# Batch 1 preparation for the self-attention layer (normalise, transpose, Q/K/V projections) rescheduled from ahead of that attention to underneath its first steps

A Trainium2 kernel in raw Bass, reviewed for correctness before it was run.

## The reference

~~~python
import numpy as np
import jax
import jax.numpy as jnp
def _softmax(x, axis=-1):
    return jax.nn.softmax(x, axis=axis)
def _gelu(x):
    return jax.nn.gelu(x, approximate=True)
def _silu(x):
    return jax.nn.silu(x)
def _sigmoid(x):
    return jax.nn.sigmoid(x)
def _layernorm(x, axis=-1, eps=1e-05):
    m = jnp.mean(x, axis=axis, keepdims=True)
    v = jnp.var(x, axis=axis, keepdims=True)
    return (x - m) / jnp.sqrt(v + eps)
def _scatter_add(tgt, idx, src, axis=0):
    return tgt.at[idx].add(src)
def _segment_sum(src, seg, n):
    return jax.ops.segment_sum(src, seg, n)
kernel_name = 'mk_xattn_seq_d2_seqx_r4_a4f9e6'
def setup_inputs(seed: int=0):
    np.random.seed(seed)
    _w = jnp.asarray
    def _rec_inputs():
        import jax
        import jax.numpy as jnp
        _rk = jax.random.key(seed)
        x = -0.0002928 + 1 * jax.random.normal(jax.random.fold_in(_rk, 1), (2, 1024, 256), jnp.float32)
        _lenS = 1024 - jax.random.randint(jax.random.fold_in(_rk, 7), (2,), 0, max(1, 1024 // 4) + 1, jnp.int32)
        _lenS2 = 77 - jax.random.randint(jax.random.fold_in(_rk, 8), (2,), 0, max(1, 77 // 4) + 1, jnp.int32)
        _ctx_1024P = jax.random.normal(jax.random.fold_in(_rk, 11), (2, 16, 256), jnp.float32)
        _ctx_1024c = jax.random.dirichlet(jax.random.fold_in(_rk, 511), 0.3 * jnp.ones((16,), jnp.float32), (2, 77))
        _ctx_1024t = jnp.einsum('bsk,bkd->bsd', _ctx_1024c, _ctx_1024P)
        _ctx_1024t = _ctx_1024t * jax.lax.rsqrt(jnp.mean(jnp.square(_ctx_1024t)) + 1e-12) * 0.953939
        ctx_1024 = -1.39393e-06 + 0.999914 * (_ctx_1024t + 0.3 * jax.random.normal(jax.random.fold_in(_rk, 611), (2, 77, 256), jnp.float32))
        return (x, ctx_1024)
    x, ctx_1024 = _rec_inputs()
    def _L0_xattn_setup():
        import jax, jax.numpy as jnp
        import numpy as np
        B, S, D, H = (2, 512, 256, 16)
        DH = D // H
        def _split_heads(x):
            bsz, slen, _ = x.shape
            return x.reshape(bsz, slen, H, DH).transpose(2, 0, 1, 3)
        key = jax.random.key(seed)
        ks = jax.random.split(key, 9)
        def rn(k, shape, scale=1.0):
            return jax.random.normal(k, shape, dtype=jnp.float32) * scale
        w_scale = 1.0 / np.sqrt(D)
        return {'queries': rn(ks[0], (B, S, D)), 'keys': rn(ks[1], (B, S, D)), 'values': rn(ks[2], (B, S, D)), 'Wq': rn(ks[3], (D, D), w_scale), 'bq': rn(ks[4], (D,), w_scale), 'Wk': rn(ks[5], (D, D), w_scale), 'bk': rn(ks[6], (D,), w_scale), 'Wv': rn(ks[7], (D, D), w_scale), 'bv': rn(ks[8], (D,), w_scale)}
    _L0_xattn_all = _L0_xattn_setup()
    _L0_xattn_in = {k: v for k, v in _L0_xattn_all.items() if k in ('Wq', 'bq', 'Wk', 'bk', 'Wv', 'bv')}
    del _L0_xattn_all
    def _L1_xattn_setup():
        import jax, jax.numpy as jnp
        import numpy as np
        D = 256
        H = 16
        HD = D // H
        DFF = 1024
        B, Q, S = (4, 64, 2048)
        EPS = 1e-05
        def layernorm(x, g, b):
            mu = jnp.mean(x, axis=-1, keepdims=True)
            var = jnp.mean(jnp.square(x - mu), axis=-1, keepdims=True)
            return (x - mu) * jax.lax.rsqrt(var + EPS) * g + b
        def split_heads(x):
            b, t, _ = x.shape
            return x.reshape(b, t, H, HD).transpose(0, 2, 1, 3)
        def merge_heads(x):
            b, h, t, hd = x.shape
            return x.transpose(0, 2, 1, 3).reshape(b, t, h * hd)
        def attention(q, k, v):
            scale = 1.0 / jnp.sqrt(jnp.asarray(HD, q.dtype))
            scores = jnp.einsum('bhqd,bhkd->bhqk', q, k) * scale
            attn = jax.nn.softmax(scores, axis=-1)
            return jnp.einsum('bhqk,bhkd->bhqd', attn, v)
        key = jax.random.key(seed)
        ks = jax.random.split(key, 12)
        s = 0.02
        rn = lambda k, shp: jax.random.normal(k, shp, dtype=jnp.float32) * s
        return {'queries': jax.random.normal(ks[0], (B, Q, D), dtype=jnp.float32), 'context': jax.random.normal(ks[1], (B, S, D), dtype=jnp.float32), 'sa_in_w': rn(ks[2], (3 * D, D)), 'sa_in_b': jnp.zeros((3 * D,), jnp.float32), 'sa_out_w': rn(ks[3], (D, D)), 'sa_out_b': jnp.zeros((D,), jnp.float32), 'ln1_g': jnp.ones((D,), jnp.float32), 'ln1_b': jnp.zeros((D,), jnp.float32), 'cq_w': rn(ks[4], (D, D)), 'cq_b': jnp.zeros((D,), jnp.float32), 'ck_w': rn(ks[5], (D, D)), 'ck_b': jnp.zeros((D,), jnp.float32), 'cv_w': rn(ks[6], (D, D)), 'cv_b': jnp.zeros((D,), jnp.float32), 'co_w': rn(ks[7], (D, D)), 'co_b': jnp.zeros((D,), jnp.float32), 'ln2_g': jnp.ones((D,), jnp.float32), 'ln2_b': jnp.zeros((D,), jnp.float32), 'w1': rn(ks[8], (DFF, D)), 'b1': jnp.zeros((DFF,), jnp.float32), 'w2': rn(ks[9], (D, DFF)), 'b2': jnp.zeros((D,), jnp.float32), 'ln3_g': jnp.ones((D,), jnp.float32), 'ln3_b': jnp.zeros((D,), jnp.float32)}
    _L1_xattn_all = _L1_xattn_setup()
    _L1_xattn_in = {k: v for k, v in _L1_xattn_all.items() if k in ('sa_in_w', 'sa_in_b', 'sa_out_w', 'sa_out_b', 'ln1_g', 'ln1_b', 'cq_w', 'cq_b', 'ck_w', 'ck_b', 'cv_w', 'cv_b', 'co_w', 'co_b', 'ln2_g', 'ln2_b', 'w1', 'b1', 'w2', 'b2', 'ln3_g', 'ln3_b')}
    del _L1_xattn_all
    return {'x': x, 'ctx_1024': ctx_1024, 'L0_xattn_Wq': _L0_xattn_in['Wq'], 'L0_xattn_bq': _L0_xattn_in['bq'], 'L0_xattn_Wk': _L0_xattn_in['Wk'], 'L0_xattn_bk': _L0_xattn_in['bk'], 'L0_xattn_Wv': _L0_xattn_in['Wv'], 'L0_xattn_bv': _L0_xattn_in['bv'], 'L1_xattn_sa_in_w': _L1_xattn_in['sa_in_w'], 'L1_xattn_sa_in_b': _L1_xattn_in['sa_in_b'], 'L1_xattn_sa_out_w': _L1_xattn_in['sa_out_w'], 'L1_xattn_sa_out_b': _L1_xattn_in['sa_out_b'], 'L1_xattn_ln1_g': _L1_xattn_in['ln1_g'], 'L1_xattn_ln1_b': _L1_xattn_in['ln1_b'], 'L1_xattn_cq_w': _L1_xattn_in['cq_w'], 'L1_xattn_cq_b': _L1_xattn_in['cq_b'], 'L1_xattn_ck_w': _L1_xattn_in['ck_w'], 'L1_xattn_ck_b': _L1_xattn_in['ck_b'], 'L1_xattn_cv_w': _L1_xattn_in['cv_w'], 'L1_xattn_cv_b': _L1_xattn_in['cv_b'], 'L1_xattn_co_w': _L1_xattn_in['co_w'], 'L1_xattn_co_b': _L1_xattn_in['co_b'], 'L1_xattn_ln2_g': _L1_xattn_in['ln2_g'], 'L1_xattn_ln2_b': _L1_xattn_in['ln2_b'], 'L1_xattn_w1': _L1_xattn_in['w1'], 'L1_xattn_b1': _L1_xattn_in['b1'], 'L1_xattn_w2': _L1_xattn_in['w2'], 'L1_xattn_b2': _L1_xattn_in['b2'], 'L1_xattn_ln3_g': _L1_xattn_in['ln3_g'], 'L1_xattn_ln3_b': _L1_xattn_in['ln3_b']}
def reference(x, ctx_1024, L0_xattn_Wq, L0_xattn_bq, L0_xattn_Wk, L0_xattn_bk, L0_xattn_Wv, L0_xattn_bv, L1_xattn_sa_in_w, L1_xattn_sa_in_b, L1_xattn_sa_out_w, L1_xattn_sa_out_b, L1_xattn_ln1_g, L1_xattn_ln1_b, L1_xattn_cq_w, L1_xattn_cq_b, L1_xattn_ck_w, L1_xattn_ck_b, L1_xattn_cv_w, L1_xattn_cv_b, L1_xattn_co_w, L1_xattn_co_b, L1_xattn_ln2_g, L1_xattn_ln2_b, L1_xattn_w1, L1_xattn_b1, L1_xattn_w2, L1_xattn_b2, L1_xattn_ln3_g, L1_xattn_ln3_b):
    import jax
    import jax.numpy as jnp
    def _L0_xattn_ref(queries, keys, values, Wq, bq, Wk, bk, Wv, bv):
        import jax, jax.numpy as jnp
        import numpy as np
        B, S, D, H = (2, 512, 256, 16)
        DH = D // H
        def _split_heads(x):
            bsz, slen, _ = x.shape
            return x.reshape(bsz, slen, H, DH).transpose(2, 0, 1, 3)
        Q = queries @ Wq + bq
        K = keys @ Wk + bk
        V = values @ Wv + bv
        Qh = _split_heads(Q)
        Kh = _split_heads(K)
        Vh = _split_heads(V)
        scale = 1.0 / jnp.sqrt(jnp.asarray(DH, dtype=Qh.dtype))
        scores = jnp.einsum('hbqd,hbkd->hbqk', Qh, Kh) * scale
        attn = jax.nn.softmax(scores, axis=-1)
        out = jnp.einsum('hbqk,hbkd->hbqd', attn, Vh)
        out = out.transpose(1, 2, 0, 3).reshape(queries.shape[0], queries.shape[1], D)
        return out + queries
    def _L1_xattn_ref(queries, context, sa_in_w, sa_in_b, sa_out_w, sa_out_b, ln1_g, ln1_b, cq_w, cq_b, ck_w, ck_b, cv_w, cv_b, co_w, co_b, ln2_g, ln2_b, w1, b1, w2, b2, ln3_g, ln3_b):
        import jax, jax.numpy as jnp
        import numpy as np
        D = 256
        H = 16
        HD = D // H
        DFF = 1024
        B, Q, S = (4, 64, 2048)
        EPS = 1e-05
        def layernorm(x, g, b):
            mu = jnp.mean(x, axis=-1, keepdims=True)
            var = jnp.mean(jnp.square(x - mu), axis=-1, keepdims=True)
            return (x - mu) * jax.lax.rsqrt(var + EPS) * g + b
        def split_heads(x):
            b, t, _ = x.shape
            return x.reshape(b, t, H, HD).transpose(0, 2, 1, 3)
        def merge_heads(x):
            b, h, t, hd = x.shape
            return x.transpose(0, 2, 1, 3).reshape(b, t, h * hd)
        def attention(q, k, v):
            scale = 1.0 / jnp.sqrt(jnp.asarray(HD, q.dtype))
            scores = jnp.einsum('bhqd,bhkd->bhqk', q, k) * scale
            attn = jax.nn.softmax(scores, axis=-1)
            return jnp.einsum('bhqk,bhkd->bhqd', attn, v)
        qn = layernorm(queries, ln1_g, ln1_b)
        qkv = qn @ sa_in_w.T + sa_in_b
        q, k, v = jnp.split(qkv, 3, axis=-1)
        sa = merge_heads(attention(split_heads(q), split_heads(k), split_heads(v)))
        sa = sa @ sa_out_w.T + sa_out_b
        x = queries + sa
        xn = layernorm(x, ln2_g, ln2_b)
        cq = split_heads(xn @ cq_w.T + cq_b)
        ck = split_heads(context @ ck_w.T + ck_b)
        cv = split_heads(context @ cv_w.T + cv_b)
        ca = merge_heads(attention(cq, ck, cv))
        ca = ca @ co_w.T + co_b
        x = x + ca
        xn = layernorm(x, ln3_g, ln3_b)
        h = jax.nn.gelu(xn @ w1.T + b1, approximate=False)
        x = x + (h @ w2.T + b2)
        return x
    x = _L0_xattn_ref(x, ctx_1024, ctx_1024, L0_xattn_Wq, L0_xattn_bq, L0_xattn_Wk, L0_xattn_bk, L0_xattn_Wv, L0_xattn_bv)
    x = _L1_xattn_ref(x, ctx_1024, L1_xattn_sa_in_w, L1_xattn_sa_in_b, L1_xattn_sa_out_w, L1_xattn_sa_out_b, L1_xattn_ln1_g, L1_xattn_ln1_b, L1_xattn_cq_w, L1_xattn_cq_b, L1_xattn_ck_w, L1_xattn_ck_b, L1_xattn_cv_w, L1_xattn_cv_b, L1_xattn_co_w, L1_xattn_co_b, L1_xattn_ln2_g, L1_xattn_ln2_b, L1_xattn_w1, L1_xattn_b1, L1_xattn_w2, L1_xattn_b2, L1_xattn_ln3_g, L1_xattn_ln3_b)
    return x
_drawn_inputs = setup_inputs
def setup_inputs(seed=0):
    import zlib
    import numpy as np
    out = dict(_drawn_inputs(seed))
    spreads = {'L1_xattn_sa_in_b': (0.0, 0.28),
     'L1_xattn_sa_out_b': (0.0, 0.1),
     'L1_xattn_ln1_g': (1.0, 0.6),
     'L1_xattn_ln1_b': (0.0, 0.8),
     'L1_xattn_cq_b': (0.0, 0.8),
     'L1_xattn_ck_b': (0.0, 0.8),
     'L1_xattn_cv_b': (0.0, 0.292),
     'L1_xattn_co_b': (0.0, 0.1),
     'L1_xattn_ln2_g': (1.0, 0.6),
     'L1_xattn_ln2_b': (0.0, 0.8),
     'L1_xattn_b1': (0.0, 0.281),
     'L1_xattn_b2': (0.0, 0.1),
     'L1_xattn_ln3_g': (1.0, 0.6),
     'L1_xattn_ln3_b': (0.0, 0.8)}
    factors = {'L0_xattn_bq': 4.17, 'L0_xattn_bk': 8.0, 'L1_xattn_cq_w': 8.0, 'L1_xattn_ck_w': 8.0}
    for name, (base, spread) in spreads.items():
        noise = np.random.default_rng([zlib.crc32(name.encode()), seed]).standard_normal(out[name].shape)
        drawn = base * np.exp(spread * noise) if base else spread * noise
        out[name] = jnp.asarray(drawn.astype(out[name].dtype))
    for name, factor in factors.items():
        out[name] = (out[name] * factor).astype(out[name].dtype)
    return out
~~~

## The kernel before

This version passed the check below.

Parts that the change does not touch are left out, as marked.

~~~python
import itertools
import concourse.bass as bass
from concourse import mybir
from contextlib import ExitStack
FP32 = mybir.dt.float32
F32R = mybir.dt.float32r
ALU = mybir.AluOpType
ACT = mybir.ActivationFunctionType
AX = mybir.AxisListType
BATCH, SEQ, DIM = 2, 1024, 256
HEADS = 16
HD = DIM // HEADS
CTX = 77
TOK = BATCH * SEQ
FF = 1024
EPS = 1e-5
SCALE = HD ** -0.5
P = 128
KC = DIM // P
NT = TOK // P
BLK = 512
NB = TOK // BLK
TPB = BLK // P
QUAD = 4
NG = BATCH * HEADS // QUAD
HALVES = SEQ // BLK
NQ = NG * HALVES
PARTS = 2
PAIR = QUAD // 2
NHEAD = P // HD
CTXP = CTX + 1
HALF = P // 2
K_BANDS, Q_BANDS = (0, 0, 1), (0, 1, 0)
SROWS = len(K_BANDS) * HD
MROWS = SROWS + PARTS
SB = 4
SIDES = 2
C_BQ0, C_BK0, C_SAQ, C_SAK, C_CQ, C_CK, C_G1, C_B1, C_G2, C_B2, C_G3, C_B3, C_F1 = range(0, 26, 2)
B_V0, B_VS, B_SO, B_CV, B_CO, B_F2 = range(6)
PER = {"proj_q0": 2, "proj_k0": 2, "proj_kc": 2, "vals_c": 4, "t_ln1": 2, "proj_q1": 2,
       "proj_k1": 2, "vals_s": 4, "t_a1": 2, "out_1": 4, "t_ln2": 2, "proj_q2": 2,
       "t_a2": 2, "out_2": 4, "t_ln3": 2, "up": 8, "down": 4}
def block_of(stage, tb, first=0, count=None):
    return [(stage, tb, i) for i in range(first, first + (count or PER[stage]))]
def chunks(i, *stages, tb):
    return [(stage, tb, i) for stage in stages]
def one_in_two(first, work):
    return {first + 2 * n: [w] for n, w in enumerate(work)}
UNDER_A0 = {
    **{n: [("load", n)] for n in range(NB)},
    8: [("load", 4), ("load", 5)],
    9: [("x1", 0)],
    10: [("norm", 0, 0), ("x1", 1), ("load", 6), ("load", 7)],
    11: [("norm", 0, 1)] + block_of("t_ln1", 0),
    12: block_of("proj_q1", 0) + block_of("t_ln1", 1),
    13: block_of("proj_k1", 0) + [("pads", "a1")],
    14: block_of("proj_q1", 1),
    15: block_of("proj_k1", 1),
}
UNDER_A1 = {
    **one_in_two(67, block_of("t_a1", 0) + block_of("out_1", 0) + [("stats", 1, 0)]
                 + block_of("t_a1", 1) + [("norm", 1, 0)] + block_of("out_1", 1) + [("stats", 1, 1)]
                 + block_of("t_ln2", 0) + [("norm", 1, 1)] + chunks(0, "proj_q2", tb=0) + block_of("t_ln2", 1)
                 + chunks(0, "proj_q2", tb=1) + chunks(1, "proj_q2", tb=0) + chunks(1, "proj_q2", tb=1)),
    98: [("keys", "a2")],
    114: [("values", "a2", 0)],
    115: [("stack", "a2", 0)],
    118: [("stack", "a2", 1), ("pads", "a2")],
    119: [("max", "a2", 0)],
    120: [("max", "a2", 1)],
    121: [("max", "a2", 2)],
    122: [("rows", "a2", 0), ("max", "a2", 3)],
    123: block_of("t_a1", 2) + [("max", "a2", 4)],
    124: [("rows", "a2", 1), ("max", "a2", 5)] + block_of("out_1", 2, 0, 1),
    125: block_of("out_1", 2, 1, 2),
    126: block_of("out_1", 2, 3, 1) + [("stats", 1, 2)],
    127: [("norm", 1, 2), ("stack", "a2", 2)],
    128: [("stack", "a2", 3)],
    130: block_of("t_ln2", 2),
}
UNDER_A2 = {
    0: block_of("t_a1", 3) + block_of("out_1", 3) + [("stats", 1, 3)],
    1: chunks(0, "proj_q2", tb=2) + [("norm", 1, 3)],
    2: block_of("t_ln2", 3) + chunks(0, "proj_q2", tb=3),
    3: chunks(1, "proj_q2", tb=2) + chunks(1, "proj_q2", tb=3),
    9: block_of("t_a2", 0),
    10: block_of("t_a2", 1) + block_of("out_2", 0, 0, 2),
    11: block_of("out_2", 0, 2, 2) + [("stats", 2, 0)] + block_of("out_2", 1, 0, 2),
    12: block_of("out_2", 1, 2, 2) + [("stats", 2, 1)],
    13: [("norm", 2, 0)],
    14: [("norm", 2, 1)] + block_of("t_ln3", 0),
    15: block_of("t_ln3", 1),
}
CHORES = ("x1", "stats", "norm", "load", "keys", "stack", "pads", "values")
class Attention:
    def __init__(self, index, key_tiles, keys, lead, rows_ahead, rows_at, buffers, under):
        self.name = f"a{index}"
        self.kt = key_tiles
        self.keys = keys
        self.steps = NQ * key_tiles
        self.last = self.steps + 3
        self.whole = key_tiles > 1
        self.units = TPB * PAIR * (SEQ // BLK) if self.whole else TPB // 2
        self.lead = lead
        self.rows_ahead = rows_ahead
        self.rows_at = rows_at
        self.buffers = buffers
        self.under = under
        self.before = [("max", self.name, u) for u in range(lead)]
        for q in range(rows_ahead):
            self.before.insert(min((q + 1) * self.units + (4 if self.whole else 1), lead) + q, ("rows", self.name, q))
        self.q0, self.g0, self.t0 = index * NQ, index * NG, 0
    def units_of(self, t):
        n = self.units // self.kt
        return range(self.lead + t * n, min(self.lead + (t + 1) * n, NQ * self.units))
    def side(self, t):
        q, kt = divmod(t, self.kt)
        n = self.units // self.kt
        work = [((i + 1) * QUAD // n - 1, ("max", self.name, u)) for i, u in enumerate(self.units_of(t))]
        if kt == self.rows_at and q + self.rows_ahead < NQ:
            work.append((2, ("rows", self.name, q + self.rows_ahead)))
        if t >= 2 and (t - 2) % self.kt == self.kt - 1 and (t - 2) // self.kt < NQ:
            work.append((3, ("out", self.name, (t - 2) // self.kt)))
        more = [w for w in self.under.get(t, []) if w[0] not in CHORES]
        work += [(min(i, QUAD - 1) if len(more) > 1 else 2, w) for i, w in enumerate(more)]
        return sorted(work, key=lambda w: w[0])
    def stacks_at(self, t):
        at = {g: HALVES * self.kt * (g - self.buffers + 1) for g in range(self.buffers, NG)}
        for k in range(NQ // BATCH * self.kt):
            for w in self.products(k):
                for g in range(QUAD + 2 * w[2], QUAD + 2 * w[2] + 2) if w[0][:5] == "proj_" else []:
                    at[g] = max(at[g], k)
        return [g for g, k in at.items() if t == k]
    def products(self, t):
        return [w for w in self.under.get(t, []) if w[0] in PER]
    def chores(self, t):
        return [w for w in self.under.get(t, []) if w[0] in CHORES]
A0 = Attention(0, 1, CTX, lead=6, rows_ahead=2, rows_at=0, buffers=4, under=UNDER_A0)
A1 = Attention(1, SEQ // P, P, lead=26, rows_ahead=1, rows_at=4, buffers=3, under=UNDER_A1)
A2 = Attention(2, 1, CTX, lead=6, rows_ahead=2, rows_at=0, buffers=4, under=UNDER_A2)
A1.t0 = A0.steps
A2.t0 = A0.steps + A1.steps
ATT = {att.name: att for att in (A0, A1, A2)}
AFTER_GROUP = {("a1", 0): (A0, 5), ("a1", 1): (A0, 6), ("a1", 2): (A0, 7), ("a2", "keys"): (A0, 7),
               ("a2", 0): (A1, 5), ("a2", 1): (A1, 6), ("a2", 2): (A1, 6), ("a2", 3): (A1, 7)}
BEFORE_A0 = [("proj_k0", 0), ("proj_q0", 0), ("keys", "a0"), ("proj_q0", 1), ("stack", "a0", 0), ("vals_c", 0),
             ("values", "a0", 0), ("stack", "a0", 1), ("proj_q0", 2), ("stack", "a0", 2), ("proj_q0", 3),
             ("side", A0, 0, len(A0.before)), ("stack", "a0", 3)]
BEFORE_A1 = [("stack", "a1", 0), ("vals_s", 0), ("x1", 2), ("vals_s", 1), ("x1", 3), ("norm", 0, 2), ("side", A1, 0, 2), ("t_ln1", 2),
             ("norm", 0, 3), ("side", A1, 2, 4), ("t_ln1", 3)]
SPREAD = [(stage, tb, i, 1) for stage, tb in (("proj_q1", 2), ("proj_k1", 2), ("proj_q1", 3), ("proj_k1", 3))
          for i in range(KC)]
BEFORE_A1 += [w for i, chunk in enumerate(SPREAD) for w in (("side", A1, 2 * i + 4, 2 * i + 6), chunk)]
BEFORE_A1 += [("values", "a1", 0), ("side", A1, 2 * len(SPREAD) + 4, len(A1.before)), ("stack", "a1", 1),
              ("vals_s", 2), ("vals_s", 3), ("proj_kc", 0), ("stack", "a1", 2)]
BEFORE_A2 = []
AFTER_A2 = [("t_a2", 2), ("t_a2", 3), ("up", 0), ("out_2", 2), ("out_2", 3), ("norm", 2, 2), ("norm", 2, 3),
            ("up", 1), ("down", 0), ("t_ln3", 2), ("t_ln3", 3), ("up", 2), ("down", 1), ("up", 3),
            ("down", 2), ("down", 3)]
PLAN = [(BEFORE_A0, A0), (BEFORE_A1, A1), (BEFORE_A2, A2), (AFTER_A2, None)]
def last_half(tb):
    return (tb // HALVES) * (NQ // BATCH) + (QUAD - 1) * HALVES + tb % HALVES
def xattn_kernel(nc, xT_d, x_d, cT_d, ident_d, cols_d, rows_d, wq0, wk0, wv0, sa_w, so_w,
                 cqw, ckw, cvw, cow, w1, w2, out):
    q_rows = nc.dram_tensor("q_rows", [3, BATCH * HEADS, SROWS, SEQ], FP32).ap()
    k_rows = nc.dram_tensor("k_rows", [BATCH * HEADS, SROWS, SEQ], FP32).ap()
    c_rows = nc.dram_tensor("c_rows", [2, HEADS, SROWS, BATCH * CTXP], FP32).ap()
    ctx = ExitStack()
    with ctx:
        def sb(name, shape, dt=FP32):
            return ctx.enter_context(nc.sbuf_tensor(name, shape, dt))
        def sem(name):
            return ctx.enter_context(nc.semaphore(name))
        fm = sb("fm", [P, KC, TOK])
        X = sb("X", [P, NT, DIM])
        A = sb("A", [P, NT, DIM])
        V = sb("V", [P, NG, SEQ // P, QUAD * HD])
        w_1 = V[:, 0:NG // 2].rearrange("p a b c -> p (a b c)").rearrange("p (k f) -> p k f", k=KC)
        w_2 = V[:, NG // 2:NG].rearrange("p a b c -> p (a b c)").rearrange("p (k f) -> p k f", k=FF // P)
        early = sb("early", [P, KC, 10 * DIM])
        w_q0, w_k0, w_v0, w_cq, w_ck, w_cv, w_so = [early[:, :, n * DIM:(n + 1) * DIM] for n in range(7)]
        w_sa = early[:, :, 7 * DIM:10 * DIM]
        w_co = sb("w_co", [P, KC, DIM])
        ctxT = sb("ctxT", [P, KC, BATCH, CTXP])
        Vc = sb("Vc", [P, 2, BATCH, DIM])
        stacks = sb("stacks", [P, A1.buffers, 2, PAIR, SEQ], F32R)
        Kst = [stacks[:, n, 0] for n in range(A1.buffers)]
        Kc = sb("Kc", [P, BATCH, HEADS // 2, 2, CTXP], F32R)
        Qst = [stacks[:, n, 1] for n in range(A1.buffers)]
        QST = {"a0": [Qst[0], Kst[0], Qst[1], Qst[2]], "a1": Qst, "a2": [Qst[2], Qst[0], Kst[0], Qst[1]]}
        Vst = sb("Vst", [P, 2, A1.kt, QUAD, 32])
        prob = sb("prob", [P, 2, QUAD, BLK])
        hid = [prob[:, :, :, :].rearrange("p a h t -> p (a h t)").rearrange("p (f t) -> p f t", f=FF // P),
               early[:, :, :].rearrange("p k n -> p (k n)")[:, 0:FF // P * BLK]
               .rearrange("p (f t) -> p f t", f=FF // P)]
        pvT = sb("pvT", [P, 2, BLK])
        split = sb("split", [P, SB, PARTS, BLK], F32R)
        mrow = sb("mrow", [TPB * PARTS * QUAD, 2, P], F32R)
        nm = sb("nm", [P, 2, 2, TPB, QUAD])
        na = sb("na", [P, 2, QUAD, TPB])
        mp = sb("mp", [P, 2, P], F32R)
        rden = sb("rden", [P, 2, TPB, QUAD])
        spacer = sb("spacer", [P, 24])
        zeros = sb("zeros", [PARTS, SEQ])
        ident = sb("ident", [P, P])
        cols = sb("cols", [P, 32])
        bc = sb("bc", [P, 6, DIM])
        stats = sb("stats", [P, NT, 6])
        mv = sb("mv", [P, NT, 2])
        rstd = sb("rstd", [P, NT])
        nexp = sb("nexp", [P, NT])
        SM = ctx.enter_context(nc.psum_tensor("SM", [P, 4, BLK], FP32))
        ST = ctx.enter_context(nc.psum_tensor("ST", [P, 3, BLK], FP32))
        PV = ctx.enter_context(nc.psum_tensor("PV", [P, BLK], FP32))
        ring = [ST[:, 0, :], ST[:, 1, :], ST[:, 2, :], PV[:, :]]
        def side_bank(att, w):
            k = (PLACE[w] - SIDE_0[att.name]) % SIDES
            return SM[:, k * 2:(k + 1) * 2, :].rearrange("p n c -> p (n c)")
        def values_of(t):
            b, i = divmod(t, SEQ // P)
            return V[:, b * QUAD:(b + 1) * QUAD, i, :]
        in_k0 = sem("in_k0")
        in_ctx = sem("in_ctx")
        in_ident = sem("in_ident")
        in_xT = [sem(f"in_xT{n}") for n in range(NB)]
        in_x = sem("in_x")
        in_w = sem("in_w")
        in_cols = sem("in_cols")
        in_b = sem("in_b")
        in_ffn = sem("in_ffn")
        ctx_padded = sem("ctx_padded")
        pool_step = sem("pool_step")
        pad_ready = sem("pad_ready")
        out_done = sem("out_done")
        mm_ready = sem("mm_ready")
        fm_ready = sem("fm_ready")
        v_ready = sem("v_ready")
        x_added = [sem(f"x{n}_added") for n in range(4)]
        hid_ready = sem("hid_ready")
        x1_ready = sem("x1_ready")
        high_ready = sem("high_ready")
        low_ready = sem("low_ready")
        parts_stored = [sem(f"parts_stored{n}") for n in range(SB)]
        stat_ready = sem("stat_ready")
        mv_ready = sem("mv_ready")
        var_ready = sem("var_ready")
        rstd_ready = sem("rstd_ready")
        norm_ready = sem("norm_ready")
        bias_added = sem("bias_added")
        side_done = sem("side_done")
        side_read = sem("side_read")
        max_ready = sem("max_ready")
        mp_high = sem("mp_high")
        mp_ready = sem("mp_ready")
        rows_in = [sem(f"rows_in{n}") for n in range(2)]
        vst_ready = sem("vst_ready")
        st_done = sem("st_done")
        exp_done = sem("exp_done")
        pv_done = sem("pv_done")
        pv_out = sem("pv_out")
        rd_done = sem("rd_done")
        keys_in = sem("keys_in")
        stack_in = {att.name: [sem(f"{att.name}_stack{n}") for n in range(att.buffers)]
                    for att in (A0, A1, A2)}
        PADS = {"a1": 3, "a2": 4}
        BEFORE = {"a1": "a0", "a2": "a1"}
        LAST_CHUNK = {"a0": "proj_q0", "a1": "proj_k1", "a2": "proj_q2"}
        QP = {"a0": q_rows[0], "a1": q_rows[1], "a2": q_rows[2]}
        KP = {"a0": c_rows[0], "a1": k_rows, "a2": c_rows[1]}
        VC = {"a0": Vc[:, 0], "a2": Vc[:, 1]}
        SPLITS = {
            "proj_q0": (w_q0, 0, C_BQ0, "x", q_rows[0], Q_BANDS),
            "proj_k0": (w_k0, 0, C_BK0, "c", c_rows[0], K_BANDS),
            "proj_kc": (w_ck, 0, C_CK, "c", c_rows[1], K_BANDS),
            "proj_q1": (w_sa, 0, C_SAQ, "x", q_rows[1], Q_BANDS),
            "proj_k1": (w_sa, DIM, C_SAK, "x", k_rows, K_BANDS),
            "proj_q2": (w_cq, 0, C_CQ, "x", q_rows[2], Q_BANDS),
        }
        GAINS = {"t_ln1": (C_G1, C_B1), "t_ln2": (C_G2, C_B2), "t_ln3": (C_G3, C_B3)}
        READER = {"vals_c": v_ready, "vals_s": v_ready, "out_1": x_added[1], "out_2": x_added[2], "down": x_added[3],
                  "up": hid_ready}
        READ, PLACE, CHUNK = {}, {}, {}
        ring_order, counts, SIDE_0, RING_END = [], {}, {}, {}
        def enlist_side(att, w):
            PLACE[w] = counts["side"]
            counts["side"] += 1
            READ[w] = (side_read, counts["side"])
            if w[0] in SPLITS:
                CHUNK[w] = len(CHUNK)
        counts["side"] = 0
        for between, att in PLAN:
            if att:
                SIDE_0[att.name] = counts["side"]
            for stage, tb, *more in between:
                if stage == "side":
                    for w in tb.before[more[0]:more[1]]:
                        enlist_side(att, w)
                elif stage in PER:
                    for w in block_of(stage, tb, *more):
                        who = low_ready if stage in SPLITS else fm_ready if stage[:2] == "t_" \
                            else READER[stage]
                        counts[who.name] = counts.get(who.name, 0) + 1
                        PLACE[w] = len(ring_order)
                        ring_order.append(w)
                        READ[w] = (who, counts[who.name])
                        if stage in SPLITS:
                            CHUNK[w] = len(CHUNK)
            if att:
                RING_END[att.name] = len(ring_order)
                for t in range(att.last):
                    for _slot, w in att.side(t):
                        enlist_side(att, w)
        def side_in_bank(w):
            return side_done, PLACE[w] + 1
        def input_of(w):
            stage, tb, _i = w
            if stage in GAINS:
                return norm_ready, (int(stage[-1]) - 1) * NT + (tb + 1) * TPB
            if stage in ("t_a1", "t_a2"):
                return READ["out", "a" + stage[-1], last_half(tb)]
            if stage == "proj_q0":
                return in_xT[tb], 32 if tb == 0 else 16
            if stage == "down":
                return hid_ready, (tb + 1) * (FF // P)
            before = {"proj_q1": "t_ln1", "proj_k1": "t_ln1", "vals_s": "t_ln1", "proj_q2": "t_ln2",
                      "out_1": "t_a1", "out_2": "t_a2", "up": "t_ln3"}
            if stage in before:
                return READ[before[stage], tb, KC - 1]
            return (ctx_padded, 1) if stage == "proj_k0" else (in_ctx, 16 * 3)
        def width_of(w):
            return BLK if SPLITS[w[0]][3] == "x" else BATCH * CTXP
        def stored(eng, w):
            for k in range(SB):
                if n := len(range(k, CHUNK[w] + 1, SB)):
                    eng.wait_ge(parts_stored[k], 16 * len(K_BANDS) * n)
        block = ctx.enter_context(nc.Block())
        @block.sync
        def _(sp):
            def load(tile, src, done):
                sp.dma_start(tile, src.rearrange("(k p) n -> p k n", p=P)).then_inc(done, 16)
            for b in range(BATCH):
                load(ctxT[:, :, b, 0:CTX], cT_d[:, b * CTX:(b + 1) * CTX], in_k0)
            load(w_k0[:, :, :], wk0, in_k0)
            load(w_q0[:, :, :], wq0, in_xT[0])
            for tb in range(NB):
                columns = slice(tb * BLK, (tb + 1) * BLK)
                load(fm[:, :, columns], xT_d[:, columns], in_xT[tb])
                if tb == 1:
                    sp.dma_start(bc[:, :, :], rows_d.rearrange("a n -> (a n)").partition_broadcast(P)
                                 .rearrange("p (a n) -> p a n", a=6)).then_inc(in_b, 16)
                    load(w_v0[:, :, :], wv0, in_ctx)
                    load(w_cv[:, :, :], cvw, in_ctx)
                    load(w_ck[:, :, :], ckw, in_ctx)
            def late_load(what):
                if what < NB:
# ... lines 356 to 361 left out
            def store_parts(w):
# ... lines 363 to 369 left out
                sp.wait_ge(*READ[w])
                for band, part in enumerate(SPLITS[stage][5]):
                    sp.dma_start(dst[:, band * HD:(band + 1) * HD, :], split[:, n % SB, part, 0:width].bitcast(FP32)) \
                      .then_inc(parts_stored[n % SB], 16)
            def stack(att, g):
                n = g % att.buffers
                if g >= att.buffers:
# ... lines 377 to 395 left out
            def chore(w):
                att = ATT[w[1]] if w[0] in ("keys", "stack") else None
                if w[0] == "keys":
                    if att is A0:
# ... lines 400 to 408 left out
                elif w[0] == "load":
                    late_load(w[1])
                elif w[0] == "stack":
                    stack(att, w[2])
            def side(w):
                if w[0] == "rows":
# ... lines 415 to 423 left out
            def between(stages):
                for stage, tb, *more in stages:
                    if stage == "side":
                        for w in tb.before[more[0]:more[1]]:
                            side(w)
                    elif stage in SPLITS:
                        for w in block_of(stage, tb, *more):
                            store_parts(w)
                    elif stage in CHORES:
                        chore((stage, tb, *more))
            def attention(att):
                for t in range(att.last):
# ... lines 436 to 442 left out
                    for g in att.stacks_at(t):
                        stack(att, g)
            between(BEFORE_A0)
            attention(A0)
            between(BEFORE_A1)
            attention(A1)
            sp.wait_ge(vst_ready, A1.g0 + NG)
            load(w_1, w1, in_ffn)
            load(w_2, w2, in_ffn)
# ... lines 452 to 458 left out
        def _(pe):
            mm = nc.tensor.matmul
            BY_TOKEN = {"vals_s": (w_sa, 2 * DIM), "out_1": (w_so, 0), "out_2": (w_co, 0)}
            def product(w, ps):
                stage, tb, i = w
                if i == 0:
                    pe.wait_ge(*input_of(w))
                if w == ("proj_q1", 0, 0):
                    pe.wait_ge(in_w, 16 * 4)
                if stage in SPLITS:
                    weight, w0, *_r = SPLITS[stage]
                    width = width_of(w)
                    for k in range(KC):
                        src = fm[:, k, tb * BLK:(tb + 1) * BLK] if width == BLK \
                            else ctxT[:, k].rearrange("p b c -> p (b c)")
                        last = mm(ps[:, 0:width], weight[:, k, w0 + i * P:w0 + (i + 1) * P],
                                  src, start=(k == 0), stop=(k == KC - 1))
                elif stage[:2] == "t_":
                    for n in range(TPB):
                        last = nc.tensor.transpose(ps[:, n * P:(n + 1) * P],
                                                   A[:, tb * TPB + n, i * P:(i + 1) * P], ident[:, :])
                elif stage in BY_TOKEN:
                    weight, w0 = BY_TOKEN[stage]
                    t0 = (tb * TPB + i) * P
                    for k in range(KC):
                        last = mm(ps[:, 0:DIM], fm[:, k, t0:t0 + P], weight[:, k, w0:w0 + DIM],
                                  start=(k == 0), stop=(k == KC - 1))
                elif stage == "vals_c":
                    weight, b = (w_v0, w_cv)[i // BATCH], i % BATCH
                    for k in range(KC):
                        last = mm(ps[0:CTX, 0:DIM], ctxT[:, k, b, 0:CTX], weight[:, k, :],
                                  start=(k == 0), stop=(k == KC - 1))
                elif stage == "up":
                    for k in range(KC):
                        last = mm(ps[:, 0:BLK], w_1[:, k, i * P:(i + 1) * P], fm[:, k, tb * BLK:(tb + 1) * BLK],
                                  start=(k == 0), stop=(k == KC - 1))
                else:
                    for f in range(FF // P):
# ... lines 497 to 506 left out
            def side(host, w):
# ... lines 508 to 515 left out
                if kind == "max":
                    q, v = divmod(which, att.units)
                    g, j = divmod(q, HALVES)
                    Q = QST[att.name][g % att.buffers]
# ... lines 520 to 552 left out
            def between(stages):
                for stage, tb, *more in stages:
                    if stage == "side":
                        for w in tb.before[more[0]:more[1]]:
                            side(tb, w)
                    elif stage in PER:
                        for w in block_of(stage, tb, *more):
                            r = PLACE[w]
                            if r >= len(ring):
                                pe.wait_ge(*READ[ring_order[r - len(ring)]])
                            product(w, ring[r % len(ring)]).then_inc(mm_ready, 1)
            def ring_empty(att):
                for w in ring_order[RING_END[att.name] - len(ring):RING_END[att.name]]:
                    pe.wait_ge(*READ[w])
            def attention(att):
                def scores(t, h):
# ... lines 569 to 576 left out
                    mm(ST[0:att.keys, n % 3, :], keys_of(att, g, h, kt),
                       QST[att.name][g % att.buffers][rows, h // 2, j * BLK:(j + 1) * BLK], start=True, stop=True) \
                        .then_inc(st_done, 1)
                def values(t):
                    q, kt = divmod(t, att.kt)
                    g = q // HALVES
# ... lines 583 to 598 left out
                for t in range(att.last):
                    work = att.side(t)
                    if att.whole and 1 <= t <= att.steps:
                        values(t - 1)
                    for n in range(PAIR):
                        if att.whole:
                            score_units(t * QUAD + 3 + 2 * n, 2 - n)
                        else:
                            score_units(t * QUAD + 2 * n, 2)
                            if n == 1 and 1 <= t <= att.steps:
                                values(t - 1)
                        for slot, w in work:
                            if slot // 2 == n:
# ... lines 612 to 615 left out
            attention(A0)
            between(BEFORE_A1)
            attention(A1)
            between(BEFORE_A2)
            attention(A2)
# ... lines 621 to 623 left out
        def _(act):
# ... lines 625 to 628 left out
            def high(w, ps):
                n, width = CHUNK[w], width_of(w)
                c = SPLITS[w[0]][2] + w[2]
                if n >= SB:
                    act.wait_ge(parts_stored[n % SB], 16 * len(K_BANDS) * (n // SB))
                act_fn(split[:, n % SB, 0, 0:width], ps[:, 0:width], ACT.Identity, bias=cols[:, c:c + 1]) \
                    .then_inc(high_ready, 1)
            def between(stages):
                for stage, tb, *more in stages:
                    for w in block_of(stage, tb, *more) if stage in PER else []:
                        ps, i = ring[PLACE[w] % len(ring)], w[2]
                        if stage in SPLITS:
                            act.wait_ge(mm_ready, PLACE[w] + 1)
# ... lines 642 to 685 left out
            attention(A0)
            between(BEFORE_A1)
            attention(A1)
            between(BEFORE_A2)
            attention(A2)
            between(AFTER_A2)
        @block.vector
        def _(dve):
# ... lines 694 to 696 left out
            def read_out(w, ps):
# ... lines 698 to 711 left out
                t = tb * TPB + i
                if stage == "vals_s":
                    return vec.tensor_tensor(values_of(t), groups_of(ps[:, 0:DIM]), groups_of(bc[:, B_VS, :]),
                                             ALU.add)
# ... lines 716 to 734 left out
            def chore(w):
                if w[0] == "x1":
                    tb = w[1]
                    dve.wait_ge(in_x, 16 * NB)
# ... lines 739 to 742 left out
                elif w[0] == "stats":
                    statistics(w[1], w[2])
                elif w[0] == "norm":
                    n, tb = w[1], w[2]
                    dve.wait_ge(rstd_ready, n * NB + tb + 1)
# ... lines 748 to 799 left out
            def between(stages):
                for stage, tb, *more in stages:
                    if stage == "side":
                        for w in tb.before[more[0]:more[1]]:
                            side(tb, w)
                    elif stage in CHORES:
                        chore((stage, tb, *more))
                    elif stage in SPLITS or stage in READER and stage != "up":
                        for w in block_of(stage, tb, *more):
                            dve.wait_ge(mm_ready, PLACE[w] + 1)
                            read_out(w, ring[PLACE[w] % len(ring)]).then_inc(READ[w][0], 1)
                        if stage in ("out_1", "out_2"):
                            statistics(int(stage[-1]), tb)
# ... lines 813 to 822 left out
            attention(A0)
            between(BEFORE_A1)
            attention(A1)
            between(BEFORE_A2)
            attention(A2)
            between(AFTER_A2)
        @block.gpsimd
        def _(pool):
# ... lines 831 to 862 left out
            def stationary(att, g):
# ... lines 864 to 874 left out
                if att.whole:
                    if g % QUAD == 0:
                        pool.wait_ge(*READ["vals_s", 2 * (g // QUAD) + 1, TPB - 1])
                    gp.tensor_copy(Vst[:, g % 2, :, :, 0:HD], V[:, g].rearrange("p k (h d) -> p k h d", h=QUAD)) \
                        .then_inc(vst_ready, 1)
# ... lines 880 to 884 left out
            def pads(att):
                old, last = AFTER_GROUP["a1", 0] if att is A1 else AFTER_GROUP["a2", 2]
                pool.wait_ge(st_done, (old.t0 + (last + 1) * HALVES * old.kt) * QUAD)
                step(space())
                pad(Kst[0], 1.0 if att is A1 else 0.0)
                padded()
            def side(w):
# ... lines 892 to 915 left out
            def chore(w):
                if w[0] == "pads":
                    pads(ATT[w[1]])
                elif w[0] == "values":
                    stationary(ATT[w[1]], w[2])
                elif w[0] in ("x1", "stats"):
                    rsqrt(0 if w[0] == "x1" else w[1], w[-1])
            def between(stages):
                for stage, tb, *more in stages:
                    if stage == "side":
                        for w in tb.before[more[0]:more[1]]:
                            side(w)
                    elif stage in CHORES:
                        chore((stage, tb, *more))
                        if stage == "norm":
                            add_bias(tb, *more)
                    elif stage in ("out_1", "out_2"):
                        rsqrt(int(stage[-1]), tb)
            def attention(att):
                for t in range(att.last):
# ... lines 936 to 942 left out
                    for w in att.chores(t - 1):
                        if w[0] == "norm":
                            add_bias(w[1], w[2])
            between(BEFORE_A0)
            attention(A0)
            between(BEFORE_A1)
            attention(A1)
            between(BEFORE_A2)
            attention(A2)
            between(AFTER_A2)
def kernel(**inputs):
# ... lines 954 to 963 left out
    columns = _np.concatenate([L0["bq"], L0["bk"], sa_b[0:DIM], sa_b[DIM:2 * DIM], L1["cq_b"], L1["ck_b"],
                               L1["ln1_g"], L1["ln1_b"], L1["ln2_g"], L1["ln2_b"], L1["ln3_g"], L1["ln3_b"],
                               L1["b1"]]).reshape(32, P).T
    rows = _np.stack([L0["bv"], sa_b[2 * DIM:], L1["sa_out_b"], L1["cv_b"], L1["co_b"], L1["b2"]])
    arrays = [
        ("xT", x.T), ("x", x), ("ctxT", c.T), ("ident", _np.eye(P, dtype=_np.float32)),
# ... lines 970 to 975 left out
    for name, a in arrays:
        a = _np.ascontiguousarray(a)
        feeds[f"in_{name}"] = a
        args.append(nc.dram_tensor(f"in_{name}", a.shape, _mybir.dt.from_np(a.dtype), kind="ExternalInput").ap())
    args.append(nc.dram_tensor("out_0", (TOK, DIM), _mybir.dt.float32, kind="ExternalOutput").ap())
# ... lines 981 to 984 left out
~~~

## The change

Before the change, the second batch's layer-norm, transposes, Q/K projections and values all ran in `BEFORE_A1`, so attention A1 could not start until both batches were prepared. Apart from `proj_kc`, the new schedule keeps only what batch 0 needs in front of A1. The batch 1 work becomes side work in `UNDER_A1` at steps 1 to 41, one product every second step, using the side PSUM banks. Batch 1's groups are first read by a compute engine well past step 41, so their preparation should hide under batch 0's attention.

~~~diff
--- before.py
+++ after.py
@@ -56,9 +56,17 @@
     13: block_of("proj_k1", 0) + [("pads", "a1")],
     14: block_of("proj_q1", 1),
     15: block_of("proj_k1", 1),
 }
+BATCH_1 = [w for tb in (2, 3) for stage in ("proj_k1", "proj_q1", "vals_s") for w in block_of(stage, tb)]
 UNDER_A1 = {
+    1: [("x1", 2)],
+    4: [("x1", 3)],
+    5: [("norm", 0, 2)],
+    7: block_of("t_ln1", 2),
+    8: [("norm", 0, 3)],
+    10: block_of("t_ln1", 3),
+    **{11 + 2 * n: [w] for n, w in enumerate(BATCH_1)},
     **one_in_two(67, block_of("t_a1", 0) + block_of("out_1", 0) + [("stats", 1, 0)]
                  + block_of("t_a1", 1) + [("norm", 1, 0)] + block_of("out_1", 1) + [("stats", 1, 1)]
                  + block_of("t_ln2", 0) + [("norm", 1, 1)] + chunks(0, "proj_q2", tb=0) + block_of("t_ln2", 1)
                  + chunks(0, "proj_q2", tb=1) + chunks(1, "proj_q2", tb=0) + chunks(1, "proj_q2", tb=1)),
@@ -145,15 +153,10 @@
                ("a2", 0): (A1, 5), ("a2", 1): (A1, 6), ("a2", 2): (A1, 6), ("a2", 3): (A1, 7)}
 BEFORE_A0 = [("proj_k0", 0), ("proj_q0", 0), ("keys", "a0"), ("proj_q0", 1), ("stack", "a0", 0), ("vals_c", 0),
              ("values", "a0", 0), ("stack", "a0", 1), ("proj_q0", 2), ("stack", "a0", 2), ("proj_q0", 3),
              ("side", A0, 0, len(A0.before)), ("stack", "a0", 3)]
-BEFORE_A1 = [("stack", "a1", 0), ("vals_s", 0), ("x1", 2), ("vals_s", 1), ("x1", 3), ("norm", 0, 2), ("side", A1, 0, 2), ("t_ln1", 2),
-             ("norm", 0, 3), ("side", A1, 2, 4), ("t_ln1", 3)]
-SPREAD = [(stage, tb, i, 1) for stage, tb in (("proj_q1", 2), ("proj_k1", 2), ("proj_q1", 3), ("proj_k1", 3))
-          for i in range(KC)]
-BEFORE_A1 += [w for i, chunk in enumerate(SPREAD) for w in (("side", A1, 2 * i + 4, 2 * i + 6), chunk)]
-BEFORE_A1 += [("values", "a1", 0), ("side", A1, 2 * len(SPREAD) + 4, len(A1.before)), ("stack", "a1", 1),
-              ("vals_s", 2), ("vals_s", 3), ("proj_kc", 0), ("stack", "a1", 2)]
+BEFORE_A1 = [("stack", "a1", 0), ("vals_s", 0), ("vals_s", 1), ("values", "a1", 0), ("proj_kc", 0), ("stack", "a1", 1),
+             ("side", A1, 0, len(A1.before)), ("stack", "a1", 2)]
 BEFORE_A2 = []
 AFTER_A2 = [("t_a2", 2), ("t_a2", 3), ("up", 0), ("out_2", 2), ("out_2", 3), ("norm", 2, 2), ("norm", 2, 3),
             ("up", 1), ("down", 0), ("t_ln3", 2), ("t_ln3", 3), ("up", 2), ("down", 1), ("up", 3),
             ("down", 2), ("down", 3)]
~~~

## The check

The check is the build for the chip, then a run in the instruction-level simulator with its race detector on. The run must end, and the outputs must be finite and agree with the reference within bounds. The ways it can end:

A. it passes
B. a data race: two accesses to the same memory (SBUF, PSUM or DRAM) that nothing orders, a PSUM bank conflict among them
C. a semaphore race: a wait that different increments can meet, or an increment or clear that is not ordered with a wait and can change what the wait sees
D. deadlock or hang: instructions wait on each other for ever, whether the build finds the cycle, the simulator stops, or the run times out
E. NaN or inf turns up in an output or on the way
F. wrong values: finite, but they differ from the reference by more than the check allows
G. a read of memory that was never written or still holds another tile's data, or an access out of bounds
H. the build refuses the kernel: no space, an operand or instruction that the hardware rules do not allow, or a check of the builder such as low-precision accumulation
I. the chip stops the program with an error

## The review, before the run

The diff changes only schedule tables. Counts, places and chunk numbers are derived from those tables, so the risk lies in fixed assumptions about order.

**Q/K rows through DRAM (highest risk).** Each `proj_q0`, `proj_q1`, `proj_q2` or `proj_k1` chunk goes to `split`, then by DMA to `q_rows` or `k_rows`. `stack` later loads those rows back. The order comes from `stored(eng, w)`, which waits on `parts_stored` only for chunks numbered up to `CHUNK[w]`. Which chunk to wait for is fixed by `LAST_CHUNK = {"a0": "proj_q0", "a1": "proj_k1", ...}`, presumably used in the elided body of `stack`. This is right only if `proj_k1` is the last projection of a batch.

- The old `SPREAD` ran q1, k1, q1, k1, and `UNDER_A0` still does so at steps 12 to 15.
- `BATCH_1` iterates `("proj_k1", "proj_q1", "vals_s")`, so q now comes after k.

Chunk numbers:
- `proj_k0` 0–1, `proj_q0` 2–9, batch 0 q1/k1 10–17, `proj_kc` 18–19.
- `proj_k1` tb 2 is 20–21, `proj_q1` tb 2 is 22–23, `proj_k1` tb 3 is 24–25, `proj_q1` tb 3 is 26–27.

A wait for `("proj_k1", 3, i)` covers chunks up to 24 or 25. Chunk 26 (slot 2, seventh use) needs `parts_stored[2] >= 48*7`, but the wait asks only for 48*6. Chunk 27 is likewise uncovered. The next wait on `parts_stored[2]` that would cover chunk 26 is ACT's in `high` for chunk 30, a `proj_q2` chunk after step 100.

Timing of the first reader:
- `proj_q1` tb 3, i=0 runs at step 31, and SP issues its three stores there.
- `stacks_at` gives `at[4] = max(32, 31) = 32`, so SP issues `stack(A1, 4)` one step later.
- That stack reads heads 16–19 over all 1024 columns of `q_rows[1]`. Columns 512–1023 are what chunk 26 is still writing.
- Buffer reuse needs group 1's scores, but `score_units(t * QUAD + 3 + 2 * n, 2 - n)` issues step 31's last score before the slot-2 projection. That wait does not cover the store.

Both transfers are issued from SP. The Trainium skill, "DMA: Bandwidth & Descriptors", says a later DMA on the same queue is not ordered after an earlier one's write; only the completion semaphore orders them. Groups 5 and 6 at steps 48 and 64 lack the same wait.

**Checked and found safe**
- K rows for batch 1: chunks 20, 21, 24 and 25 are covered by the `proj_k1` wait.
- Stack steps: g=4..7 load at 32, 48, 64 and 80. Group 4's first max unit is 128, at step (128−26)/2 = 51.
- V: the last `vals_s` is at step 41. `stationary` for g=4 waits `READ["vals_s", 3, 3]`, which now resolves to `side_read`. Group 4's values start at step 64.
- Ring: 14 entries before A0, then 8 `vals_s` and 2 `proj_kc`, so `RING_END["a1"]` = 24. `ring_empty` waits for the right last four.
- `split` reuse: `high` waits with `n // SB` on the new numbering, which matches execution order.
- Normalise chain: x1 at 1 and 4, norm at 5 and 8, transposes at 7 and 10. `input_of` asks `norm_ready` for 12 and 16, in order.
- `A` tiles of batch 1: A1 first overwrites them at step 73, long after `t_ln1`.
- `fm`: blocks 2 and 3 are rewritten after `proj_q0`, and PE order plus `side_done` protects them.
- Side PSUM: `vals_s` uses 256 columns and `t_ln1` 512, each within one bank of the side pair.
- Table keys: 1–41 do not collide with 67 and later.
- Deadlock: no new wait found that points forward; PE at step 7 waits for DVE work at step 5.
- Dtypes are unchanged.

**Least trust:** the k-before-q order in `BATCH_1` against `LAST_CHUNK["a1"] = "proj_k1"`. The remaining doubt is the unseen body of `stack`, and whether the detector treats one queue's DMAs as ordered.

A 12%, B 73%, C 2%, D 5%, E 2%, F 2%, G 3%, H 1%, I 0%.

Forecast: B.

## The result

The version failed with a data race.

~~~text
RaceCondition: Single-core race (core 0)
READ(q_rows) without proper synchronization with prior op WRITE(q_rows) that updates parts_stored2 to 304, but this READ only waited on parts_stored2 >= 288. Both are SDMA packets (numbered per (queue, engine) ring, over the whole run, in the order their producers registered them): prior is packets on HWDGE queue of SP (qSPDynamicHW) engines 0,1,2,3,4,5,6,7 (#242 on engine 0); current is packets on HWDGE queue of SP (qSPDynamicHW) engines 0,1,2,3,4,5,6,7,8,9,10,11,12,13,14,15 (#246 on engine 0): the two DMAs spray these bytes over their engines differently (or the simulator does not know which [cut]
Prior Instruction I-379 :  SP DMACopy wait:S[side_read]>=188 out=[dt.float32@q_rows_set+2359808:[[49152, 8], [1024, 16], [1, 512]]] in=[dt.float32@split_set+2048:[[4096, 128], [1, 1], [1, 512]]] queue=qSPDynamicHW mode=Copy oob_is_err=True cce_op=AluOpType.bypass single_packet=False ant_dge_precooked=False  update:S[parts_stored2]+=16
Current Instruction I-388 :  SP DMACopy out=[dt.float32@stacks_set+6144:[[12288, 48], [1024, 2], [1, 1024]]] in=[dt.float32@q_rows_set+2359296:[[1024, 48], [98304, 2], [1, 1024]]] queue=qSPDynamicHW mode=Copy oob_is_err=True cce_op=AluOpType.bypass single_packet=False ant_dge_precooked=True  update:S[a1_stack1]+=16
~~~

## The repair

A later version passed the same check. Against the failing version:

~~~diff
--- before.py
+++ after.py
@@ -51,19 +51,19 @@
     8: [("load", 4), ("load", 5)],
     9: [("x1", 0)],
     10: [("norm", 0, 0), ("x1", 1), ("load", 6), ("load", 7)],
     11: [("norm", 0, 1)] + block_of("t_ln1", 0),
     12: block_of("proj_q1", 0) + block_of("t_ln1", 1),
     13: block_of("proj_k1", 0) + [("pads", "a1")],
     14: block_of("proj_q1", 1),
     15: block_of("proj_k1", 1),
 }
-BATCH_1 = [w for tb in (2, 3) for stage in ("proj_k1", "proj_q1", "vals_s") for w in block_of(stage, tb)]
+BATCH_1 = [w for tb in (2, 3) for stage in ("proj_q1", "proj_k1", "vals_s") for w in block_of(stage, tb)]
 UNDER_A1 = {
     1: [("x1", 2)],
     4: [("x1", 3)],
     5: [("norm", 0, 2)],
     7: block_of("t_ln1", 2),
     8: [("norm", 0, 3)],
     10: block_of("t_ln1", 3),
     **{11 + 2 * n: [w] for n, w in enumerate(BATCH_1)},
     **one_in_two(67, block_of("t_a1", 0) + block_of("out_1", 0) + [("stats", 1, 0)]
~~~

## Why

**The fault.** A projection chunk is stored from a slot of `split` to DRAM, and `stack` later loads it back. The load is ordered after the stores through `stored(eng, w)`. For each slot `k`, that function waits for `16 * len(K_BANDS) * n`, where `n` counts only the chunks of that slot numbered up to `CHUNK[w]`. For A1 the chunk comes from `LAST_CHUNK`, whose entry is `"a1": "proj_k1"`. That entry is right only while a batch's last Q/K chunk is a `proj_k1` chunk. The new `BATCH_1` iterates `("proj_k1", "proj_q1", "vals_s")`, so `proj_q1` now comes last.

**The arithmetic.**
- Chunk numbers are `proj_k0` 0–1, `proj_q0` 2–9, batch 0's q1/k1 10–17 and `proj_kc` 18–19. Batch 1 follows: k1 20–21, q1 22–23, k1 24–25, q1 26–27.
- For chunk 24 or 25, slot 2 counts chunks 2, 6, 10, 14, 18 and 22. Six times 48 is 288, which is the tool's "only waited on parts_stored2 >= 288".
- Chunk 26 is the seventh use of slot 2. Its first store raises the semaphore to 304, the tool's other number.

**The two instructions.**
- The write starts at element 2359808 of `q_rows`. Layer 1, head 16 starts at 2359296, so the write covers rows 0–15 of heads 16–23 from column 512 on. Its source offset 2048 is slot 2, part 0. This is `("proj_q1", 3, 0)`.
- Its wait `side_read>=188` agrees. There are 76 side items under A0 and 27 in `A1.before`. Up to the product at step 31 of A1 there are 63 `max`, 4 `rows`, 3 `out` and 15 products, and the sum is 188.
- The read starts at 2359296, takes 48 rows of heads 16 and 18 over all 1024 columns, and fills `Qst[1]` under `a1_stack1`. This is part of `stack` for group 4, which `stacks_at` puts at step 32, one step after the write.

Both DMAs sit on SP's queue, but the write uses engines 0–7 and the read engines 0–15. The message names this difference, or a second reason that is cut off, and the checker takes nothing from their order of issue. No wait on SP between them covers chunk 26's stores.

**The repair.** Its only line swaps the tuple to `("proj_q1", "proj_k1", "vals_s")`. Chunks 24–25 become q1 and 26–27 become k1, both of block 3. A wait taken at chunk 26 or 27 asks slot 2 for seven uses, 336. It also covers chunks 24 and 25, the late query rows. The load then truly waits for the completed stores, so this is a cure and not a silencing. The stack steps do not move: the last chunk with i=0 still falls at step 31, and `at[4]` stays 32. The rest of the rescheduling is untouched and passed.

Batch 0 already used q before k, as did the passing version. Changing `LAST_CHUNK["a1"]` to `proj_q1` instead would suit the failing batch 1 order. If the same entry serves both batches, though, batch 0's k1 chunks 16–17 would be left uncovered (not run).

**Not settled.** The body of `stack` is left out, so its use of `LAST_CHUNK` is inferred and the index `i` it passes to `stored` is not visible; 24 and 25 give the same 288. The run stopped at group 4. That groups 5 and 6 had the same gap follows from the arithmetic only.

## On a chip

Yes, it can do harm: the load may fetch columns 512–1023 of the batch 1 query rows before their store has landed, which can give wrong attention scores with no error. This rests on the Trainium skill, "DMA: Bandwidth & Descriptors", which states that DMAs on one queue are not ordered and that only the full completion count shows the data has landed. How often the timing would expose it is not shown.

## The review in hindsight

The review named the cause and chose the right letter. The deciding step was to renumber the chunks from the tables and put them beside `LAST_CHUNK`: "Chunk 26 (slot 2, seventh use) needs `parts_stored[2] >= 48*7`, but the wait asks only for 48*6." The 48*6 is the message's 288; the message's 304 is the count after the first of chunk 26's three stores, which together bring it to 48*7 = 336. The review also gave the right semaphore, group and steps 31 and 32.

It kept two doubts: the unseen body of `stack`, and "whether the detector treats one queue's DMAs as ordered". The access patterns in the message narrow the second. The store's outer dimension is 8 heads and the load's is 48 rows. By the skill's rule for how many engines a DMA uses, that is 8 engines against 16, so half of the load's rings never carried the store.

## What to carry to other kernels

When a change reorders producers whose completion wait names only the last one, renumber them and check that the named one is still last. Compute the awaited count and the needed count for each reader, slot by slot. A store and a later load of the same bytes, issued from the same DMA queue, still need a wait that covers the store's completion, all the more when their shapes use different numbers of engines.
